# A change to a kernel

A Trainium2 kernel in raw Bass. Each change is traced through the code before it is run; then its result is given, and at the end why.

## The inputs

The reference program's inputs, by name, type and shape:

~~~text
x: int32 [64, 256]
L0_tok_embed_weight: float32 [68, 128]
L0_attn_attention_weights: float32 [128, 128]
L0_ffn_router_w: float32 [128, 8]
L0_ffn_w1: float32 [8, 128, 512]
L0_ffn_b1: float32 [8, 512]
L0_ffn_w2: float32 [8, 512, 128]
L0_ffn_b2: float32 [8, 128]
L0_ffn_gamma: float32 [8, 128]
L0_ffn_beta: float32 [8, 128]
L1_attn_W_in: float32 [644, 128]
L1_attn_conv_w: float32 [384, 1, 4]
L1_attn_conv_b: float32 [384]
L1_attn_A_log: float32 [4]
L1_attn_dt_bias: float32 [4]
L1_attn_D: float32 [4]
L1_attn_norm_w: float32 [256]
L1_attn_W_out: float32 [128, 256]
L1_ffn_W1: float32 [128, 128]
L1_ffn_b1: float32 [128]
L1_ffn_W2: float32 [128, 128]
L1_ffn_b2: float32 [128]
~~~

## The kernel

This version passes the check below. Parts that the changes do not touch are left out, as marked.

~~~python
from contextlib import ExitStack
import concourse.bass as bass
from concourse import mybir
F32 = mybir.dt.float32
F32R = mybir.dt.float32r
U8 = mybir.dt.uint8
I32 = mybir.dt.int32
U32 = mybir.dt.uint32
ALU = mybir.AluOpType
ACT = mybir.ActivationFunctionType
AX = mybir.AxisListType
P = 128
BANK = 512
EPS_LN = 1e-5
EPS_FFN = 1e-6
EPS_RMS = 1e-5
def lm_tower(nc, x, emb, attn_w, router_w, w1, b1, w2, b2, gamma, beta,
             W_in, conv_w, conv_b, A_log, dt_bias, Dskip, norm_w, W_out,
             tri_w1, tri_b1, tri_w2, tri_b2, out):
    B, T = x.shape
    V, D = emb.shape
    E, _, F = w1.shape
    FT = F // P
    CONV, _, TAPS = conv_w.shape
    H = A_log.shape[0]
    DI = norm_w.shape[0]
    HD = DI // H
    NS = (CONV - DI) // 2
    CB = CONV // P
    ND = 4 * H
    RR = B * V
    N2 = 2 * P
    NI = RR // N2
    NTILE = RR // P
    CH = T // P
    NCH = B * CH
    TOPK = 2
    NX = (TOPK * RR + E * (N2 - 1)) // N2
    NSL = 2 * NX
    W12 = 2 * F + FT
    W3 = F + 3 * D
    NK = RR // N2
    assert D == P and CH == 2 and RR % N2 == 0 and V < P and F % P == 0 and RR * TOPK < 1 << 20
    ctx = ExitStack()
    with ctx:
        def sb(name, shape, dt=F32):
            return ctx.enter_context(nc.sbuf_tensor(name, shape, dt))
        def sem(name):
            return ctx.enter_context(nc.semaphore(name))
        bank = [ctx.enter_context(nc.psum_tensor(f"bank{i}", [P, BANK], F32)) for i in range(8)]
        REGION = 16384 + 1920
        early = ExitStack()
        x_hi, x_lo = (early.enter_context(nc.sbuf_tensor(n, [P, 2, N2], F32R, side="right")) for n in ("x_hi", "x_lo"))
        up_w = early.enter_context(nc.sbuf_tensor("up_w", [P, 4, W12], F32R, side="right"))
        down_w = early.enter_context(nc.sbuf_tensor("down_w", [P, 4, W3], F32, side="right"))
        region = [early.enter_context(nc.sbuf_tensor("early", [P, REGION - 4 * N2 - 4 * (W12 + W3)], F32, side="right"))]
        xrow_r = up_w[:, :, 0:2 * D].rearrange("p q (j d) -> p q j d", j=2)
        place = [0]
        def phase():
            place[0] = 0
        def take(shape, dt=F32):
            size = 1
            for s in shape[1:]:
                size *= s
            view = region[0][0:shape[0], place[0]:place[0] + size]
            place[0] += size
            assert place[0] <= region[0].shape[1], place[0]
            if dt != F32:
                view = view.bitcast(dt)
            if len(shape) > 2:
                axes = "abcd"[:len(shape) - 1]
                view = view.rearrange(f"p ({' '.join(axes)}) -> p {' '.join(axes)}",
                                      **dict(zip(axes[1:], shape[2:])))
            return view
        ident = sb("ident", [P, P])
        upper = sb("upper", [P, P])
        later = sb("later", [P, P])
        later_r = ctx.enter_context(nc.sbuf_tensor("later_r", [P, P], F32R))
        mean_w = sb("mean_w", [P, P])
        vocab = sb("vocab", [V, 1])
        experts8 = sb("experts8", [P, E])
        rev8 = sb("rev8", [P, E])
        half_pow = sb("half_pow", [P, 1])
        eps_ln = sb("eps_ln", [P, 1])
        eps_ffn = sb("eps_ffn", [P, 1])
        onehot = sb("onehot", [V, B, T], U8)
        hT = sb("hT", [P, RR])
        xT = sb("xT", [P, RR])
        arena = sb("arena", [P, NCH * P])
        up_t = arena[:, 0:E * W12].rearrange("p (e w) -> p e w", e=E)
        down_t = arena[:, E * W12:E * (W12 + W3)].rearrange("p (e w) -> p e w", e=E)
        RAW = E * W12
        tok_r = x_hi[0:B, 0, :]
        sel_r = x_hi[0:B, 1, 0:B]
        h3 = arena[:, :]
        region_first = region[0]
        region[0] = xT
        phase()
        emb_sb = take([V, D])
        attn_sb = take([D, D])
        router_sb = sb("router_sb", [D, E])
        b1_rows = take([E * FT, P])
        NZX = 2 * DI + 2 * NS
        win_rows = take([P, NZX // P, D])
        windt_rows = take([H, D])
        win_T = sb("win_T", [D, NZX])
        windt_T = sb("windt_T", [D, H])
# ... lines 108 to 113 left out
        upper_r = ctx.enter_context(nc.sbuf_tensor("upper_r", [P, P], F32R))
        dt_all = ctx.enter_context(nc.sbuf_tensor("dt_all", [V, B, ND], F32R))
# ... lines 116 to 124 left out
        trib2_bc = sb("trib2_bc", [P, P])
        counts = sb("counts", [V, B])
        rden = sb("rden", [V, B])
        lne = take([V, D])
        lneT = take([D, V])
        projT = take([D, V])
        tanh_s = take([V, V])
        expT = take([V, V])
        stat = sb("stat", [P, 16])
        GA = 4
        weighted = take([V, 2, GA, D])
        embc = take([V, D])
        ssq = take([V, 4, GA])
        sdv_h = take([V, 4, GA])
        rstd_h = take([V, 4, GA])
        spare = down_w[0:V, :, :].rearrange("v q w -> v (q w)")[:, 0:7 * GA * D].rearrange("v (q j d) -> v q j d", q=7, j=GA)
        h1rows, crows = spare[:, 0:4], spare[:, 4:7]
        tok_i = take([B, T], I32)
        region[0] = region_first
        phase()
        logits = take([P, NK * 2, E])
        top_v = take([P, TOPK, NTILE])
        first = take([P, TOPK, NTILE])
        score = take([P, 2, NTILE, E])
        gdiff = take([P, NTILE])
        gexp = take([P, NTILE])
        pick = take([P, TOPK, NTILE, E])
        pos = take([P, TOPK, 3, NTILE])
        kept = place[0]
        w1_sb = take([P, E, F])
        csq = take([V, 2, GA, D])
        xrows = take([V, 4, GA, D])
        unused = csq.rearrange("v s j d -> v (s j d)").rearrange("v (n t) -> v n t", t=T)
        count_tile = take([P, NX])
        count_lo = take([P, P])
        count_hi = take([P, NSL])
        row_id = take([P, NTILE])
        place[0] = kept
        mask, placed, prod = (take([P, NTILE, E]) for _ in range(3))
        total, cum, carry = (take([P, E, NTILE]) for _ in range(3))
        tiles_more = take([P, E, RR // N2])
        tiles_of = take([P, 4, E])
        tile_past = take([P, NX, E - 1])
        tile_e = take([P, NX])
        HOT = 8
        lo_hot = [x.rearrange("p s n -> p (s n)").rearrange("p (q w) -> p q w", w=P) for x in (x_hi, x_lo)]
        hi_hot = take([P, HOT, NSL])
        hi_row = up_w[:, 0, 0:HOT * NSL].rearrange("p (q w) -> p q w", w=NSL)
        count256 = sb("count256", [P, RR // N2])
        gates = sb("gates", [P, NTILE, TOPK])
        pos_u = sb("pos_u", [P, TOPK, NTILE], U32)
        slot_row = sb("slot_row", [P, NSL], U32)
        tile_ei = sb("tile_ei", [P, NX], I32)
        xd = nc.dram_tensor("xd", [RR, D], F32, kind="Internal").ap()
        hd = nc.dram_tensor("hd", [RR, D], F32, kind="Internal").ap()
        sd = nc.dram_tensor("sd", [RR, 3 * D], F32, kind="Internal").ap()
        yd = nc.dram_tensor("yd", [NX * N2, D], F32, kind="Internal").ap()
# ... lines 182 to 186 left out
        yrow = take([P, 4, 2, D])
        hid = take([P, 2, FT, N2])
        bns = take([P, 2, 2, 6])
        agg = take([P, 2, 2, 2])
        sdv = take([P, 2, 2])
        rsd = take([P, 2, 2])
        place[0] = NTILE * D
        yg = take([P, 4, TOPK, D])
        x2 = take([P, 2, D])
# ... lines 196 to 201 left out
        def rounded(name, shape):
            return ctx.enter_context(nc.sbuf_tensor(name, shape, F32R, side="right"))
# ... lines 204 to 208 left out
        LATE = REGION - 4 * T - 12 * D - 2 * CH * ND - 2 * CH * H * P
        region[0] = ctx.enter_context(nc.sbuf_tensor("late", [P, LATE], F32, side="right"))
# ... lines 211 to 243 left out
        TD = 4
        phase()
        NT = NCH // TD
# ... lines 247 to 259 left out
        S = {n: sem(n) for n in names}
        class Chain:
            def __init__(self, eng, name):
                self.eng, self.sem, self.base, self.n = eng, S[name], 0, 0
            def start(self, base):
                self.base, self.n = base, 0
            def link(self, ins):
                self.n += 1
                ins.then_inc(self.sem, 1)
                self.eng.wait_ge(self.sem, self.base + self.n)
        def bc_rows(ap, n):
            return ap.unsqueeze(0).to_broadcast([n] + list(ap.shape))
        def turn(m, r, lag):
            return m + (r - lag) // 4
        def rolling(eng, step, count, body, depth, first=0):
            first = max(first, -(-depth // body))
            full = count // body
            for k in range(first * body):
                step(k // body, k % body, lambda lag: k >= lag)
            with eng.Fori(first, full) as m:
                for r in range(body):
                    step(m, r, lambda lag: True)
            for k in range(full * body, count + depth):
                step(k // body, k % body, lambda lag: k - lag < count)
        def wait_past(eng, name, value):
            if not (isinstance(value, int) and value <= 0):
                eng.wait_ge(S[name], value)
        def held(eng, value):
            return value if isinstance(value, int) else eng.snap(value)
        TAPS_LEFT = TAPS - 1
        COUNT_DVE = B // 2 - 12
        COUNT_ACT = range(COUNT_DVE)
        N_ATT, N_ROUT, N_FFN = 2, 13 + CH + CB, 3 + E
        ROWS_BEFORE = [32 * (B // GA // 4) for q in range(4)]
        ROWS_STORED = [ROWS_BEFORE[q] + 32 * ((NTILE + 3 - q) // 4) for q in range(4)]
        block = ctx.enter_context(nc.Block())
        @block.sync
        def _(sp):
            sp.dma_start(tok_i, x).then_inc(S["tok_ld"], 16)
            att = [(emb_sb[:, :], emb), (attn_sb[:, :], attn_w)]
            for dst, src in att:
                sp.dma_start(dst, src).then_inc(S["ld_att"], 16)
            sp.dma_start(w1_sb, w1.rearrange("e d f -> d e f")).then_inc(S["ld_w1"], 16)
            rout = [(router_sb[:, :], router_w), (b1_rows[:, :], b1.rearrange("e (c p) -> (e c) p", p=P)),
                    (win_rows[:, :, :], W_in[0:NZX, :].rearrange("(c p) d -> p c d", p=P)),
                    (windt_rows[:, :], W_in[NZX:NZX + H, :]),
                    (wout_rows[:, :], W_out), (tri1_rows[:, :], tri_w1), (tri2_rows[:, :], tri_w2),
                    (normw_rows, norm_w.rearrange("(c p) -> c p", p=P)),
                    (tap_col[:, :, :], conv_w.rearrange("(c p) o k -> p c (o k)", p=P)),
                    (alog_bc[:, :], bc_rows(A_log, P)), (dtb_bc[:, :], bc_rows(dt_bias, V)),
                    (trib1_col[:, :], tri_b1.unsqueeze(1)), (trib2_bc[:, :], bc_rows(tri_b2, P))]
            rout += [(d_bc[:, c, :], bc_rows(Dskip, P)) for c in range(CH)]
            rout += [(bias_col[:, c:c + 1], conv_b[c * P:(c + 1) * P].unsqueeze(1)) for c in range(CB)]
            for dst, src in rout:
                sp.dma_start(dst, src).then_inc(S["ld_rout"], 16)
            for n, src in enumerate((b2, gamma, beta)):
                sp.dma_start(down_t[:, :, F + n * D:F + (n + 1) * D], bc_rows(src, P)).then_inc(S["ld_ffn"], 16)
            for e in range(E):
                sp.dma_start(down_t[:, e, 0:F].rearrange("p (c d) -> p c d", d=D),
                             w2[e].rearrange("(c p) d -> p c d", p=P)).then_inc(S["ld_ffn"], 16)
            for k in range(B // GA + 1):
                q, p = k % 4, (k - 1) % 4
                if k < B // GA:
                    sp.wait_ge(S["at_h"], k + 1)
                    sp.dma_start(hd.rearrange("(b v) d -> v b d", v=V)[:, k * GA:(k + 1) * GA, :], h1rows[:, q]).then_inc(S[f"row_st{q}"], 16)
                if k >= 1:
                    sp.wait_ge(S["at_x"], k)
                    sp.dma_start(xd.rearrange("(b v) d -> v b d", v=V)[:, (k - 1) * GA:k * GA, :], xrows[:, p]).then_inc(S[f"row_st{p}"], 16)
            def expert_weights(m, r, k):
                e = sp.value_load(tile_ei[0:1, bass.ds(k, 1)], min_val=0, max_val=E - 1)
                wait_past(sp, "f_relu", 2 * (k - 3))
                sp.dma_start(up_w[:, r:r + 1, :].bitcast(F32), up_t[:, bass.ds(e, 1), :]).then_inc(S[f"ring{r}"], 16)
                wait_past(sp, "f_y", k - 3)
                sp.dma_start(down_w[:, r:r + 1, :], down_t[:, bass.ds(e, 1), :]).then_inc(S[f"ld_d{r}"], 16)
            def expert_sp(m, r, valid):
                k = 4 * m + r
                if valid(0):
                    expert_weights(m, r, k)
                if isinstance(m, int) and k == 3:
                    for q in range(4):
                        sp.wait_ge(S[f"row_st{q}"], ROWS_BEFORE[q])
                    sp.dma_start(hrows, hd.rearrange("(n p) d -> p n d", p=P)).then_inc(S["ld_h"], 16)
                if valid(4):
                    sp.wait_ge(S["f_y"], k - 3)
                    sp.dma_start(yd.rearrange("(n p) d -> p n d", p=P)[:, bass.ds(2 * (k - 4), 2), :], yrow[:, r]).then_inc(
                        S[f"st{r}"], 16)
            sp.wait_ge(S["ld_ffn"], 16 * N_FFN)
            sp.wait_ge(S["w1_cut"], 2)
            sp.wait_ge(S["x_slot"], 1)
# ... lines 349 to 351 left out
            def combine_sp(m, r, valid):
                k = 4 * m + r
                if valid(3):
                    q = (r - 3) % 4
                    rows = sd.rearrange("(n p) d -> p n d", p=P)[:, bass.ds(k - 3, 1), :]
                    sp.wait_ge(S["x_slot"], 1)
                    sp.wait_ge(S["n_lo"], NX + k - 2)
                    sp.dma_start(rows[:, :, 0:2 * D], xrow_r[:, q:q + 1].rearrange("p a j d -> p a (j d)").bitcast(F32)).then_inc(
                        S[f"row_st{q}"], 16)
                    sp.dma_start(rows[:, :, 2 * D:3 * D], h2[:, q:q + 1, :]).then_inc(S[f"row_st{q}"], 16)
            rolling(sp, combine_sp, NTILE, 4, 3)
            def sequence_sp(m, r, valid):
                k = 4 * m + r
                if valid(2):
                    s = (r - 2) % 2
                    sp.wait_ge(S["k_s"], k - 1)
                    sp.dma_start(cz[0:NS, s, :], sbc[NS:2 * NS, s, :]).then_inc(S[f"cz{s}"], 16)
                if valid(0):
                    sp.wait_ge(S["s_dt"], 1)
                    wait_past(sp, "k_hg", k - 3)
                    sp.dma_start(rows_r[:, r:r + 1, :].bitcast(F32), sd.rearrange("(b v) d -> v b d", v=V)[:, bass.ds(k, 1), :]).then_inc(
                        S[f"ring{r}"], 16)
            for q in range(4):
                sp.wait_ge(S[f"row_st{q}"], ROWS_STORED[q])
            sp.wait_ge(S["s_dt"], 1)
            rolling(sp, sequence_sp, B, 4, 2)
            rows = out.rearrange("b (c p) d -> p (b c) d", p=P)
            with sp.Fori(1, NT // 4 + 1) as m:
                for q in range(4):
                    sp.wait_ge(S["m_fin"], 4 * m - 3 + q)
                    sp.dma_start(rows[:, bass.ds(4 * TD * m - (4 - q) * TD, TD), :], fin[:, q]).then_inc(S[f"st{q}"], 16)
            for q in range(4):
                sp.wait_ge(S[f"st{q}"], 16 * (NT // 4 + (NX + 3 - q) // 4))
        @block.gpsimd
        def _(pool):
# ... lines 387 to 409 left out
            for t, n, scale, per in ((count256, RR // N2, N2, 0), (count_tile, NX, 1, 0), (count_lo, P, 1, 0),
                                     (count_hi, NSL, 1, 0), (row_id, NTILE, P, 1)):
                g.iota(t[:, :], pattern=[[scale, n]], base=-RR // 2 if t is row_id else 0, channel_multiplier=per,
                       allow_small_or_imprecise_dtypes=True).then_inc(S["const_ok"], 1)
            pool.wait_ge(S["ld_w1"], 16)
            g.tensor_copy(up_t[:, :, 0:F].bitcast(F32R), w1_sb).then_inc(S["w1_cut"], 1)
            pool.wait_ge(S["w1_cut"], 1)
            g.tensor_tensor(up_t[:, :, F:2 * F].bitcast(F32R), w1_sb, up_t[:, :, 0:F], ALU.subtract).then_inc(S["w1_cut"], 1)
            pool.wait_ge(S["e_ln"], 1)
            for k in range(B // GA):
                q, s, c = k % 4, k % 2, k % 3
                pool.wait_ge(S["at_c"], k + 1)
                wait_past(pool, "at_ss", k - 1)
                g.tensor_tensor(csq[:, s], crows[:, c], crows[:, c], ALU.mult).then_inc(S["at_sq"], 1)
                wait_past(pool, f"row_st{q}", 32 * (k // 4))
                g.tensor_tensor(h1rows[:, q].rearrange("v j d -> v (j d)"), crows[:, c].rearrange("v j d -> v (j d)"),
                                stat[0:V, 6:7].to_broadcast([V, GA * D]), ALU.add).then_inc(S["at_h"], 1)
            def gather(dst, src, rows, sem):
                g.indirect_dma_start(out=dst, out_offset=None, in_=src,
                                     in_offset=bass.IndirectOffsetOnAxis(ap=rows, axis=0)).then_inc(S[sem], 16)
            for q in range(4):
                pool.wait_ge(S[f"row_st{q}"], ROWS_BEFORE[q])
            pool.wait_ge(S["x_slot"], 1)
            for i in range(NX + 2):
                if i < NX:
                    wait_past(pool, "f_tr", i - 3)
                    wait_past(pool, "f_xb", i - 3)
                    for j in range(2):
                        gather(xg[:, i % 4, j, :], xd, slot_row[:, 2 * i + j:2 * i + j + 1], f"ga{i % 4}")
                k = i - 2
                if k >= 0:
                    pool.wait_ge(S[f"ga{k % 4}"], 32 * (k // 4 + 1))
                    pool.wait_ge(S[f"ld_d{k % 4}"], 16 * (k // 4 + 1))
                    wait_past(pool, "n_sum", k - 1)
                    g.tensor_tensor(xb[:, k % 2].rearrange("p (j d) -> p j d", d=D), xg[:, k % 4],
                                    down_w[:, k % 4, F:F + D].unsqueeze(1).to_broadcast([P, 2, D]), ALU.add).then_inc(S["f_xb"], 1)
            for q in range(4):
                pool.wait_ge(S[f"st{q}"], 16 * ((NX + 3 - q) // 4))
            for n in range(NTILE):
                pool.wait_ge(S["n_sum"], NX + max(n - 3, 0))
                for j in range(TOPK):
                    gather(yg[:, n % 4, j, :], yd, pos_u[:, j, n:n + 1], f"ga{n % 4}")
            pool.wait_ge(S["s_dt"], 1)
            for q in range(4):
                pool.wait_ge(S[f"row_st{q}"], ROWS_STORED[q])
            pool.wait_ge(S["ld_rout"], 16 * N_ROUT)
            g.memset(cz, 0.0).then_inc(S["zero_ok"], 1)
            g.tensor_copy(later_r[:, :], later[:, :])
            g.tensor_copy(upper_r[:, :], upper[:, :]).then_inc(S["zero_ok"], 1)
            def heads(ap):
                return ap.rearrange("p c (h d) -> p (c h) d", h=H)
            def over_heads(ap):
                return ap.rearrange("p c h -> p (c h)").unsqueeze(2).to_broadcast([P, CH * H, HD])
            def step(m, r, valid):
                k = 4 * m + r
# ... lines 465 to 469 left out
                if valid(0):
# ... lines 471 to 476 left out
                    for part, masks in enumerate((amask_hi, amask_lo)):
                        g.affine_select(out=masks[:, 0], in_=steps[:, 0, part * H:(part + 1) * H].unsqueeze(2).to_broadcast([P, H, P]),
                                        compare_op=ALU.is_ge, fill=0.0, base=0, pattern=[[0, H], [1, P]],
                                        channel_multiplier=-1).then_inc(S["k_mask"], 1)
                if valid(3):
                    i, s, q = k - 3, (r - 3) % 2, (r - 3) % 4
                    pool.wait_ge(S["k_sq"], i + 1)
                    wait_past(pool, "k_rs", i - 1)
                    g.tensor_tensor(rms[:, s, :], ssum[:, s, :], half_pow[:, :].to_broadcast([P, CH]), ALU.pow).then_inc(S["k_pw"], 1)
                if valid(3):
                    i, s, q = k - 3, (r - 3) % 2, (r - 3) % 4
                    pool.wait_ge(S["k_pw"], 2 * i + 1)
                    if valid(1):
                        pool.wait_ge(S["k_dec"], 2 * i + 6)
                    g.tensor_tensor(rinv[:, s, 0, :], rms[:, s, :], eps_ln[:, :].to_broadcast([P, CH]), ALU.add).then_inc(S["k_pw"], 1)
                if valid(1):
                    i, s, q = k - 1, (r - 1) % 2, (r - 1) % 4
# ... lines 494 to 503 left out
                if valid(1):
                    i, s, q = k - 1, (r - 1) % 2, (r - 1) % 4
                    pool.wait_ge(S["k_ms"], i + 1)
                    wait_past(pool, "k_xtl", i - 1)
                    g.tensor_tensor(edge0[:, s, :], decay[:, s, 0, :, P - 1], upper[:, P - 1:P].to_broadcast([P, H]), ALU.mult).then_inc(S["k_e0"], 1)
                if valid(1):
                    i, s, q = k - 1, (r - 1) % 2, (r - 1) % 4
# ... lines 511 to 515 left out
                if valid(1):
# ... lines 517 to 520 left out
                    g.tensor_tensor(xtail[:, :].rearrange("p (h d) -> p h d", h=H), xdt[:, 0, :].rearrange("p (h d) -> p h d", h=H),
                                    edge0[:, s, :].unsqueeze(2).to_broadcast([P, H, HD]), ALU.mult).then_inc(S["k_xtl"], 1)
                if valid(0):
                    i, s, q = k - 0, r % 2, r % 4
# ... lines 525 to 535 left out
            def mlp_pool(m, r, valid):
                k = 4 * m + r
                if valid(0):
                    now = k - 3 if isinstance(k, int) else pool.snap(k - 3)
                    pool.wait_ge(S["k_fin"], B)
                    wait_past(pool, "m_fin", now)
                    g.tensor_tensor(res[:, r], h3[:, bass.ds(k * TD * P, TD * P)].rearrange("p (c d) -> p c d", d=D),
                                    trib2_bc[:, :].unsqueeze(1).to_broadcast([P, TD, D]), ALU.add).then_inc(S["m_res"], 1)
            rolling(pool, mlp_pool, NT, 4, 3)
        @block.tensor
        def _(pe):
# ... lines 547 to 557 left out
            for n in range(B // 2):
# ... lines 559 to 562 left out
                if n == 23:
# ... lines 564 to 574 left out
                    t.transpose(bank[2][:, P:2 * P], tri2_rows[:, :], ident[:, :])
                    t.transpose(bank[2][:, 2 * P:2 * P + E * FT], b1_rows[:, :], ident[0:E * FT, 0:E * FT]).then_inc(S["w_tr"], 1)
            pe.wait_ge(S["e_exp"], 1)
            pe.wait_ge(S["e_cnt"], 1)
# ... lines 579 to 581 left out
            def logits_of(k):
                pe.wait_ge(S["at_s"], k + 1)
                for n in range(k * GA * V // P, (k + 1) * GA * V // P):
                    last = mm(bank[0][:, n * E:(n + 1) * E], hT[:, n * P:(n + 1) * P], router_sb[:, :], start=True, stop=True)
                last.then_inc(S["r_lg"], 1)
# ... lines 587 to 605 left out
            for c in range(NTILE * TOPK // 4):
# ... lines 607 to 609 left out
                    last = mm(bank[4][:, 0:NSL], lo_hot[c % 2][:, j, :], hi_row[:, q % HOT, :],
                              start=(q == 0), stop=(q == NTILE * TOPK - 1))
                last.then_inc(S["x_hotu"], 1)
            def up(t, s, count):
                pe.wait_ge(S["n_lo"], t + 1)
                pe.wait_ge(S[f"ring{s}"], 16 * (count + 1))
                for hb in range(FT // 2):
                    wait_past(pe, "f_relu", 2 * (t - 2) + hb + 1)
                    u = bank[2 * (s % 2) + hb]
                    for f in range(2):
                        ft = 2 * hb + f
                        for n, (w, rows) in enumerate(((0, x_hi), (0, x_lo), (F, x_hi))):
                            last = mm(u[:, f * N2:(f + 1) * N2], up_w[:, s, w + ft * P:w + (ft + 1) * P], rows[:, s % 2, :],
                                      start=(n == 0), stop=(n == 2))
                    last.then_inc(S["f_up"], 1)
            def down(t, s, count):
                pe.wait_ge(S["f_relu"], 2 * t + 2)
                pe.wait_ge(S[f"ld_d{s}"], 16 * (count + 1))
                wait_past(pe, "n_sum", t - 1)
                for j in range(2):
                    for ft in range(FT):
                        last = mm(bank[4 + s % 2][:, j * D:(j + 1) * D], hid[:, s % 2, ft, j * P:(j + 1) * P],
                                  down_w[:, s, ft * D:(ft + 1) * D], start=(ft == 0), stop=(ft == FT - 1))
                last.then_inc(S["f_dn"], 1)
            def expert_pe(m, r, valid):
                k = 4 * m + r
                if valid(0):
                    pe.wait_ge(S[f"ga{r}"], 32 * (m + 1))
                    wait_past(pe, "n_lo", k - 1)
                    for j in range(2):
                        last = t.transpose(bank[6 + r % 2][:, j * P:(j + 1) * P], xg[:, r, j, :], ident[:, :])
                    last.then_inc(S["f_tr"], 1)
                if valid(1):
                    up(k - 1, (r - 1) % 4, turn(m, r, 1))
                if valid(2):
                    down(k - 2, (r - 2) % 4, turn(m, r, 2))
            pe.wait_ge(S["x_slot"], 1)
            rolling(pe, expert_pe, NX, 4, 2)
            def combine_pe(m, r, valid):
                k = 4 * m + r
                if valid(2):
                    pe.wait_ge(S["g_x"], k - 1)
                    wait_past(pe, "g_cx", k - 3)
                    t.transpose(bank[r % 2][:, 0:P], x2[:, r % 2, :], ident[:, :]).then_inc(S["g_tx"], 1)
            rolling(pe, combine_pe, NTILE, 4, 2)
            pe.wait_ge(S["g_cx"], NTILE)
            for b in range(B):
                last = mm(bank[4][0:V, b * H:(b + 1) * H], xT[:, b * V:(b + 1) * V], windt_T[:, :], start=True, stop=True)
            last.then_inc(S["s_raw"], 1)
            P_X, P_BC, Z, SEG, Y, TURN, SC, OUT = bank
            def step(m, r, valid):
                k = 4 * m + r
                if valid(4):
# ... lines 663 to 691 left out
                if valid(1):
# ... lines 693 to 702 left out
                    for c in range(CH):
                        last = mm(P_BC[:, T + P + c * ND:T + P + (c + 1) * ND], hot_r[:, q, c * P:(c + 1) * P],
                                  dt_all[:, bass.ds(i, 1), :].rearrange("v a n -> v (a n)"), start=True, stop=True)
                    last.then_inc(S["k_dtp"], 1)
                if valid(2):
# ... lines 708 to 844 left out
        def _(act):
# ... lines 846 to 873 left out
            def expert_act(m, r, valid):
# ... lines 875 to 879 left out
                for hb in range(FT // 2):
# ... lines 881 to 890 left out
                    if valid(3) and hb == 0:
                        s = (r - 3) % 2
                        act.wait_ge(S["n_var"], k - 2)
                        a.activation(sdv[:, s, :], agg[:, s, :, 1], ACT.Sqrt, bias=eps_ffn[:, :]).then_inc(S["n_sd"], 1)
            act.wait_ge(S["w_trc"], 3)
            rolling(act, expert_act, NX, 4, 3)
            def combine_act(m, r, valid):
# ... lines 898 to 901 left out
                if valid(1):
                    q = (r - 1) % 4
                    act.wait_ge(S["g_x"], k)
                    wait_past(act, f"row_st{q}", ROWS_BEFORE[q] + 32 * turn(m, r, 1))
                    a.copy(xrow_r[:, q, 0, :], x2[:, (r - 1) % 2, :]).then_inc(S["n_hi"], 1)
                if valid(3):
                    act.wait_ge(S["g_tx"], k - 2)
                    a.copy(xT[:, bass.ds((k - 3) * P, P)], bank[(r - 3) % 2][:, 0:P]).then_inc(S["g_cx"], 1)
            rolling(act, combine_act, NTILE, 4, 3)
            act.wait_ge(S["ld_rout"], 16 * N_ROUT)
# ... lines 912 to 916 left out
            P_X, P_BC, Z, SEG, Y, TURN, SC, OUT = bank
            def step(m, r, valid):
# ... lines 919 to 973 left out
                if valid(0):
                    i, s, q = k - 0, r % 2, r % 4
                    wait_past(act, "k_hg", i - 3)
                    a.copy(hot_r[:, q, :], onehot[:, bass.ds(i, 1), :].rearrange("v a t -> v (a t)")).then_inc(S["k_hot"], 1)
                if valid(3):
                    i, s, q = k - 3, (r - 3) % 2, (r - 3) % 4
# ... lines 980 to 1012 left out
            def mlp_act(m, r, valid):
                k = 4 * m + r
                if valid(1):
                    q = (r - 1) % 2
                    act.wait_ge(S["m_xt"], k)
                    wait_past(act, "m_1", k - 2)
                    a.copy(xnT[:, q, :], bank[q][:, :]).then_inc(S["m_xtc"], 1)
                if valid(2):
                    act.wait_ge(S["m_1"], k - 1)
                    wait_past(act, "m_2", k - 3)
                    a.activation(gel[:, r % 2, :], bank[2 + r % 2][:, :], ACT.Gelu, bias=trib1_col[:, :]).then_inc(S["m_gel"], 1)
            rolling(act, mlp_act, NT, 4, 3)
        @block.vector
        def _(dve):
# ... lines 1027 to 1031 left out
            link(v.bn_aggr(stat[0:V, 6:8], stat[0:V, 0:6]))
            v.tensor_scalar(stat[0:V, 8:9], stat[0:V, 7:8], EPS_LN, None, ALU.add).then_inc(S["e_var"], 1)
            v.tensor_scalar(embc[:, :], emb_sb[:, :], stat[0:V, 6:7], None, ALU.subtract)
            dve.wait_ge(S["e_sd"], 1)
# ... lines 1036 to 1066 left out
            v.tensor_tensor(tri2_T[:, :], bank[2][:, P:2 * P], upper[:, :], ALU.mult)
            v.tensor_copy(up_t[:, :, 2 * F:W12], bank[2][:, 2 * P:2 * P + E * FT].rearrange("p (e c) -> p e c", e=E)).then_inc(S["w_trc"], 1)
            dve.wait_ge(S["e_rden"], 1)
            for k in range(B // GA + 2):
# ... lines 1071 to 1085 left out
                if k >= 2:
                    dve.wait_ge(S["at_rs"], k - 1)
                    wait_past(dve, f"row_st{q}", 32 * ((k - 2) // 4))
                    wait_past(dve, "at_t", k - 5)
                    v.tensor_tensor(xrows[:, q], crows[:, (k - 2) % 3], rstd_h[:, q, :].unsqueeze(2).to_broadcast([V, GA, D]), ALU.mult).then_inc(S["at_x"], 1)
            def each(ap):
                return ap.unsqueeze(2).to_broadcast([P, NTILE, E])
# ... lines 1093 to 1108 left out
            dve.wait_ge(S["r_ge"], 1)
            link(v.tensor_scalar(gates[:, :, 1], gexp[:, :], 1.0, None, ALU.add))
            v.memset(carry[:, :, 0:1], 0.0)
            link(v.reciprocal(gates[:, :, 0], gates[:, :, 1]))
            link(v.tensor_tensor(gates[:, :, 1], gexp[:, :], gates[:, :, 0], ALU.mult))
            def flat(ap):
                return ap.rearrange("p e n -> p (e n)")
            dve.wait_ge(S["x_cnt"], 1)
            link(v.tensor_scalar(total, bank[1][:, 0:NTILE * E].rearrange("p (n e) -> p e n", e=E), float(P), None, ALU.mult))
            link(v.tensor_tensor_scan(flat(cum), flat(carry), flat(total), 0.0, ALU.mult, ALU.add))
            link(v.tensor_tensor(tiles_more, cum[:, :, NTILE - 1:NTILE].to_broadcast([P, E, RR // N2]),
                                 count256[:, :].unsqueeze(1).to_broadcast([P, E, RR // N2]), ALU.is_gt))
            link(v.tensor_reduce(tiles_of[:, 0], tiles_more, AX.X, ALU.add))
            link(v.tensor_tensor_scan(tiles_of[:, 1], tiles_of[:, 3], tiles_of[:, 0], 0.0, ALU.mult, ALU.add))
            v.tensor_tensor(tile_past, count_tile.unsqueeze(2).to_broadcast([P, NX, E - 1]),
                            tiles_of[:, 1, 0:E - 1].unsqueeze(1).to_broadcast([P, NX, E - 1]), ALU.is_ge)
            link(v.tensor_tensor(tiles_of[:, 2], tiles_of[:, 1], tiles_of[:, 0], ALU.subtract))
            link(v.tensor_scalar(tiles_of[:, 2], tiles_of[:, 2], float(N2), -1.0, ALU.mult, ALU.add))
            link(v.tensor_reduce(tile_e, tile_past, AX.X, ALU.add))
            v.tensor_copy(tile_ei[:, :], tile_e)
            link(v.tensor_tensor(cum, cum, total, ALU.subtract))
            link(v.tensor_tensor(cum, cum, tiles_of[:, 2].unsqueeze(2).to_broadcast([P, E, NTILE]), ALU.add))
            link(v.tensor_tensor(placed, bank[0][:, 0:NTILE * E].rearrange("p (n e) -> p n e", e=E), cum.rearrange("p e n -> p n e"), ALU.add))
            for s in range(TOPK):
# ... lines 1133 to 1138 left out
            for c in range(NTILE // 2):
                o, n = 4 * (c % 2), 2 * c
                def four(ap, width):
                    return ap.rearrange("p (s n) w -> p s n w", s=TOPK) if width is None else ap.unsqueeze(3).to_broadcast([P, TOPK, 2, width])
                wait_past(dve, "x_hotu", c - 1)
                v.tensor_tensor(four(lo_hot[c % 2], None), count_lo.unsqueeze(1).unsqueeze(1).to_broadcast([P, TOPK, 2, P]),
                                four(pos[:, :, 2, n:n + 2], P), ALU.is_equal)
                v.tensor_tensor(four(hi_hot[:, o:o + 4, :], None), count_hi.unsqueeze(1).unsqueeze(1).to_broadcast([P, TOPK, 2, NSL]),
                                four(pos[:, :, 1, n:n + 2], NSL), ALU.is_equal).then_inc(S["x_hit"], 1)
                dve.wait_ge(S["x_hit"], c + 1)
                v.tensor_tensor(four(hi_row[:, o:o + 4, :], None), four(hi_hot[:, o:o + 4, :], None),
                                row_id[:, n:n + 2].unsqueeze(1).unsqueeze(3).to_broadcast([P, TOPK, 2, NSL]), ALU.mult).then_inc(S["x_hot"], 1)
            dve.wait_ge(S["x_hotu"], NTILE * TOPK // 4)
            v.tensor_scalar(slot_row[:, :], bank[4][:, 0:NSL], float(RR // 2), None, ALU.add).then_inc(S["x_slot"], 1)
            def expert_dve(m, r, valid):
                k = 4 * m + r
                if valid(0):
                    dve.wait_ge(S["n_hi"], k + 1)
                    v.tensor_tensor(x_lo[:, r % 2, :], bank[6 + r % 2][:, 0:N2], x_hi[:, r % 2, :].bitcast(F32), ALU.subtract).then_inc(S["n_lo"], 1)
                if valid(3):
                    q, s = (r - 3) % 4, (r - 3) % 2
                    dve.wait_ge(S["n_sd"], k - 2)
                    v.reciprocal(rsd[:, s, :], sdv[:, s, :])
                    for j in range(2):
                        rows = pre[:, s, j * D:(j + 1) * D]
                        last = v.scalar_tensor_tensor(out=rows, in0=rows, scalar=agg[:, s, j, 0:1], in1=down_w[:, q, F + D:F + 2 * D],
                                                      op0=ALU.subtract, op1=ALU.mult)
                    last.then_inc(S["f_ug"], 1)
                    wait_past(dve, f"st{q}", 16 * turn(m, r, 3))
                    dve.wait_ge(S["f_ug"], k - 2)
                    for j in range(2):
                        last = v.scalar_tensor_tensor(out=yrow[:, q, j, :], in0=pre[:, s, j * D:(j + 1) * D], scalar=rsd[:, s, j:j + 1],
                                                      in1=down_w[:, q, F + 2 * D:F + 3 * D], op0=ALU.mult, op1=ALU.add)
                    last.then_inc(S["f_y"], 1)
                if valid(2):
                    s = r % 2
                    dve.wait_ge(S["f_dn"], k - 1)
                    dve.wait_ge(S["f_xb"], k - 1)
                    v.tensor_tensor(pre[:, s], bank[4 + s][:, 0:N2], xb[:, s], ALU.add).then_inc(S["n_sum"], 1)
                    dve.wait_ge(S["n_sum"], k - 1)
                    for j in range(2):
                        last = v.bn_stats(bns[:, s, j, :], pre[:, s, j * D:(j + 1) * D])
                    last.then_inc(S["n_bn"], 1)
                    dve.wait_ge(S["x_slot"], 1)
                    dve.wait_ge(S["n_bn"], k - 1)
                    for j in range(2):
                        last = v.bn_aggr(agg[:, s, j, :], bns[:, s, j, :])
                    last.then_inc(S["n_var"], 1)
            rolling(dve, expert_dve, NX, 4, 3)
            def combine_dve(m, r, valid):
                k = 4 * m + r
                if valid(1):
# ... lines 1191 to 1193 left out
                    wait_past(dve, "g_tx", k - 2)
                    dve.wait_ge(S["n_hi"], NX + k - 2 if not isinstance(k, int) else NX + max(k - 2, 0))
                    dve.wait_ge(S["n_rs"], k)
                    v.tensor_scalar(x2[:, s, :], h2[:, (r - 1) % 4, :], g_agg[:, s, 0:1], g_rs[:, s:s + 1], ALU.subtract, ALU.mult).then_inc(S["g_x"], 1)
                if valid(0):
                    s = r % 2
                    dve.wait_ge(S[f"ga{r}"], 32 * (m + 1 + (NX + 3 - r) // 4))
                    wait_past(dve, f"row_st{r}", ROWS_BEFORE[r] + 32 * m)
                    v.scalar_tensor_tensor(out=h2[:, r, :], in0=yg[:, r, 0, :], scalar=gates[:, bass.ds(k, 1), 0], in1=hrows[:, bass.ds(k, 1), :].rearrange("p a d -> p (a d)"),
                                           op0=ALU.mult, op1=ALU.add).then_inc(S["g_ha"], 1)
                    dve.wait_ge(S["g_ha"], k + 1)
                    v.scalar_tensor_tensor(out=h2[:, r, :], in0=yg[:, r, 1, :], scalar=gates[:, bass.ds(k, 1), 1], in1=h2[:, r, :],
                                           op0=ALU.mult, op1=ALU.add).then_inc(S["n_sum"], 1)
                    dve.wait_ge(S["n_sum"], NX + k + 1)
# ... lines 1208 to 1217 left out
            dve.wait_ge(S["s_l"], 1)
            link(v.tensor_scalar(a_neg[:, :], a_neg[:, :], -1.0, None, ALU.mult))
            dve.wait_ge(S["s_raw"], 1)
            link(v.tensor_tensor(dt_t[:, 0, :].rearrange("p (b h) -> p b h", h=H), bank[4][0:V, 0:B * H].rearrange("p (b h) -> p b h", h=H),
                                 dtb_bc[:, :].unsqueeze(1).to_broadcast([V, B, H]), ALU.add))
            link(v.tensor_scalar(dt_t[:, 2, :], dt_t[:, 0, :], -1.0, None, ALU.mult))
            v.tensor_tensor(dt_t[:, 1, :], dt_t[:, 0, :], dt_t[:, 2, :], ALU.max).then_inc(S["s_v"], 1)
            dve.wait_ge(S["s_e"], 1)
            v.tensor_scalar(dt_t[:, 2, :], dt_t[:, 1, :], 1.0, None, ALU.add).then_inc(S["s_v"], 1)
            dve.wait_ge(S["s_v"], 2)
            link(v.tensor_scalar(dt_t[:, 3, :], dt_t[:, 2, :], 1.0, None, ALU.subtract))
            dve.wait_ge(S["s_l"], 2)
            link(v.tensor_scalar(dt_t[:, 2, :], dt_t[:, 3, :], 0.0, None, ALU.is_equal))
# ... lines 1231 to 1242 left out
            P_X, P_BC, Z, SEG, Y, TURN, SC, OUT = bank
# ... lines 1244 to 1368 left out
_INS = ['x', 'L0_tok_embed_weight', 'L0_attn_attention_weights', 'L0_ffn_router_w', 'L0_ffn_w1', 'L0_ffn_b1',
# ... lines 1370 to 1372 left out
def kernel(**inputs):
# ... lines 1374 to 1379 left out
    for name in _INS:
        a = _np.ascontiguousarray(inputs[name])
        arrays[f"in_{name}"] = a
        args.append(nc.dram_tensor(f"in_{name}", a.shape, _mybir.dt.from_np(a.dtype), kind="ExternalInput").ap())
    b, t = inputs['x'].shape
    d = inputs['L0_tok_embed_weight'].shape[1]
    out = nc.dram_tensor("out", (b, t, d), _mybir.dt.float32, kind="ExternalOutput").ap()
# ... lines 1387 to 1390 left out
~~~

## The check

Each version is built for the chip and then run in the instruction-level simulator with its race detector on. The run must end, and the outputs must be finite and agree with the reference within bounds. A version can fail by a data race, a semaphore race, a deadlock, NaN or inf, wrong values, a read of memory that it has not written, or a refusal by the build. The simulator fills memory that was never written with NaN and refuses most reads of bytes that still belong to an earlier tile.

## Change 1, to the kernel above

~~~diff
--- before.py
+++ after.py
@@ -38,7 +38,7 @@
     NX = (TOPK * RR + E * (N2 - 1)) // N2
     NSL = 2 * NX
     W12 = 2 * F + FT
-    W3 = F + 3 * D
+    W3 = 3 * D
     NK = RR // N2
     assert D == P and CH == 2 and RR % N2 == 0 and V < P and F % P == 0 and RR * TOPK < 1 << 20
     ctx = ExitStack()
@@ -88,8 +88,8 @@
         xT = sb("xT", [P, RR])
         arena = sb("arena", [P, NCH * P])
         up_t = arena[:, 0:E * W12].rearrange("p (e w) -> p e w", e=E)
-        down_t = arena[:, E * W12:E * (W12 + W3)].rearrange("p (e w) -> p e w", e=E)
-        RAW = E * W12
+        norm_t = arena[:, E * W12:E * (W12 + W3)].rearrange("p (e w) -> p e w", e=E)
+        down_t = arena[:, E * (W12 + W3):E * (W12 + W3 + F)].rearrange("p (e w) -> p e w", e=E)
         tok_r = x_hi[0:B, 0, :]
         sel_r = x_hi[0:B, 1, 0:B]
         h3 = arena[:, :]
@@ -137,8 +137,6 @@
         ssq = take([V, 4, GA])
         sdv_h = take([V, 4, GA])
         rstd_h = take([V, 4, GA])
-        spare = down_w[0:V, :, :].rearrange("v q w -> v (q w)")[:, 0:7 * GA * D].rearrange("v (q j d) -> v q j d", q=7, j=GA)
-        h1rows, crows = spare[:, 0:4], spare[:, 4:7]
         tok_i = take([B, T], I32)
         region[0] = region_first
         phase()
@@ -151,7 +149,9 @@
         pick = take([P, TOPK, NTILE, E])
         pos = take([P, TOPK, 3, NTILE])
         kept = place[0]
-        w1_sb = take([P, E, F])
+        w1_sb = up_t[:, :, F:2 * F]
+        h1rows = take([V, 4, GA, D])
+        crows = take([V, 3, GA, D])
         csq = take([V, 2, GA, D])
         xrows = take([V, 4, GA, D])
         unused = csq.rearrange("v s j d -> v (s j d)").rearrange("v (n t) -> v n t", t=T)
@@ -313,7 +313,7 @@
             for dst, src in rout:
                 sp.dma_start(dst, src).then_inc(S["ld_rout"], 16)
             for n, src in enumerate((b2, gamma, beta)):
-                sp.dma_start(down_t[:, :, F + n * D:F + (n + 1) * D], bc_rows(src, P)).then_inc(S["ld_ffn"], 16)
+                sp.dma_start(norm_t[:, :, n * D:(n + 1) * D], bc_rows(src, P)).then_inc(S["ld_ffn"], 16)
             for e in range(E):
                 sp.dma_start(down_t[:, e, 0:F].rearrange("p (c d) -> p c d", d=D),
                              w2[e].rearrange("(c p) d -> p c d", p=P)).then_inc(S["ld_ffn"], 16)
@@ -330,7 +330,7 @@
                 wait_past(sp, "f_relu", 2 * (k - 3))
                 sp.dma_start(up_w[:, r:r + 1, :].bitcast(F32), up_t[:, bass.ds(e, 1), :]).then_inc(S[f"ring{r}"], 16)
                 wait_past(sp, "f_y", k - 3)
-                sp.dma_start(down_w[:, r:r + 1, :], down_t[:, bass.ds(e, 1), :]).then_inc(S[f"ld_d{r}"], 16)
+                sp.dma_start(down_w[:, r:r + 1, :], norm_t[:, bass.ds(e, 1), :]).then_inc(S[f"ld_d{r}"], 16)
             def expert_sp(m, r, valid):
                 k = 4 * m + r
                 if valid(0):
@@ -442,7 +442,7 @@
                     pool.wait_ge(S[f"ld_d{k % 4}"], 16 * (k // 4 + 1))
                     wait_past(pool, "n_sum", k - 1)
                     g.tensor_tensor(xb[:, k % 2].rearrange("p (j d) -> p j d", d=D), xg[:, k % 4],
-                                    down_w[:, k % 4, F:F + D].unsqueeze(1).to_broadcast([P, 2, D]), ALU.add).then_inc(S["f_xb"], 1)
+                                    down_w[:, k % 4, 0:D].unsqueeze(1).to_broadcast([P, 2, D]), ALU.add).then_inc(S["f_xb"], 1)
             for q in range(4):
                 pool.wait_ge(S[f"st{q}"], 16 * ((NX + 3 - q) // 4))
             for n in range(NTILE):
@@ -622,17 +622,17 @@
                             last = mm(u[:, f * N2:(f + 1) * N2], up_w[:, s, w + ft * P:w + (ft + 1) * P], rows[:, s % 2, :],
                                       start=(n == 0), stop=(n == 2))
                     last.then_inc(S["f_up"], 1)
-            def down(t, s, count):
+            def down(t, s, e):
                 pe.wait_ge(S["f_relu"], 2 * t + 2)
-                pe.wait_ge(S[f"ld_d{s}"], 16 * (count + 1))
                 wait_past(pe, "n_sum", t - 1)
                 for j in range(2):
                     for ft in range(FT):
                         last = mm(bank[4 + s % 2][:, j * D:(j + 1) * D], hid[:, s % 2, ft, j * P:(j + 1) * P],
-                                  down_w[:, s, ft * D:(ft + 1) * D], start=(ft == 0), stop=(ft == FT - 1))
+                                  down_t[:, bass.ds(e, 1), ft * D:(ft + 1) * D].rearrange("p a c -> p (a c)"), start=(ft == 0), stop=(ft == FT - 1))
                 last.then_inc(S["f_dn"], 1)
             def expert_pe(m, r, valid):
                 k = 4 * m + r
+                down_e = pe.value_load(tile_ei[0:1, bass.ds(k - 2, 1)], min_val=0, max_val=E - 1) if valid(2) else None
                 if valid(0):
                     pe.wait_ge(S[f"ga{r}"], 32 * (m + 1))
                     wait_past(pe, "n_lo", k - 1)
@@ -642,8 +642,9 @@
                 if valid(1):
                     up(k - 1, (r - 1) % 4, turn(m, r, 1))
                 if valid(2):
-                    down(k - 2, (r - 2) % 4, turn(m, r, 2))
+                    down(k - 2, (r - 2) % 4, down_e)
             pe.wait_ge(S["x_slot"], 1)
+            pe.wait_ge(S["ld_ffn"], 16 * N_FFN)
             rolling(pe, expert_pe, NX, 4, 2)
             def combine_pe(m, r, valid):
                 k = 4 * m + r
@@ -1158,17 +1159,18 @@
                 if valid(3):
                     q, s = (r - 3) % 4, (r - 3) % 2
                     dve.wait_ge(S["n_sd"], k - 2)
+                    dve.wait_ge(S[f"ld_d{q}"], 16 * (turn(m, r, 3) + 1))
                     v.reciprocal(rsd[:, s, :], sdv[:, s, :])
                     for j in range(2):
                         rows = pre[:, s, j * D:(j + 1) * D]
-                        last = v.scalar_tensor_tensor(out=rows, in0=rows, scalar=agg[:, s, j, 0:1], in1=down_w[:, q, F + D:F + 2 * D],
+                        last = v.scalar_tensor_tensor(out=rows, in0=rows, scalar=agg[:, s, j, 0:1], in1=down_w[:, q, D:2 * D],
                                                       op0=ALU.subtract, op1=ALU.mult)
                     last.then_inc(S["f_ug"], 1)
                     wait_past(dve, f"st{q}", 16 * turn(m, r, 3))
                     dve.wait_ge(S["f_ug"], k - 2)
                     for j in range(2):
                         last = v.scalar_tensor_tensor(out=yrow[:, q, j, :], in0=pre[:, s, j * D:(j + 1) * D], scalar=rsd[:, s, j:j + 1],
-                                                      in1=down_w[:, q, F + 2 * D:F + 3 * D], op0=ALU.mult, op1=ALU.add)
+                                                      in1=down_w[:, q, 2 * D:3 * D], op0=ALU.mult, op1=ALU.add)
                     last.then_inc(S["f_y"], 1)
                 if valid(2):
                     s = r % 2
~~~

### Trace

1. The diff, in order.
   - W3 falls from F+3D to 3D, so `down_w` becomes [P, 4, 3D] and the "early" region grows by 4F words.
   - The arena tail splits into `norm_t` and `down_t`; `RAW` goes.
   - `spare`, which put `h1rows` and `crows` inside `down_w`, goes.
   - `w1_sb` becomes `up_t[:, :, F:2 * F]`; `h1rows` and `crows` are taken from the region right after `kept`.
   - b2, gamma and beta load into `norm_t`.
   - The ring DMA copies `norm_t` rows into `down_w`.
   - GpSimd reads bias columns 0:D.
   - PE `down` drops its `ld_d` wait and reads `down_t` at a register index from a new `value_load`; a `ld_ffn` wait is added ahead of the loop.
   - DVE gains a `ld_d` wait and reads columns D:2D and 2D:3D.

2. Arena split. The old total was E·(W12+F+3D). The new one is E·W12 + E·3D + E·F, the same. `norm_t` spans [E·W12, E·(W12+W3)) and `down_t` starts where it ends, with width E·F. The loader writes `down_t[:, e, 0:F]`, and F is now its full row. No overlap and no growth. `RAW` has no other printed use.

3. `w1_sb` inside `up_t`. The load waits for nothing, and no printed earlier writer touches those columns. GpSimd waits `ld_w1` 16, copies F:2F into 0:F, increments `w1_cut`, waits 1, then subtracts in place into F:2F. Input and output have the same address and step, and the second instruction is held until the first completes. The DVE bias copy writes 2F:W12, which is disjoint. SP waits `w1_cut` 2 before it reads `up_t`. This closes.

4. PE reads of `down_t`. `pe.wait_ge(S["ld_ffn"], 16 * N_FFN)`, with N_FFN = 3+E, covers all 3+E loads. `tile_ei` is written on DVE before linked instructions that precede the `x_slot` increment, and PE waits `x_slot` 1 before `rolling`. At k=2 the load reads index 0; in a middle turn m=3, r=1 it reads index 11; at the last k=NX+1 it reads NX-1. The slice is [P, 1, D] flattened to [P, D], an SBUF moving operand of the same dtype as before. Legal on the printed evidence.

5. Ring of `down_w`. DVE consumes tile k-3 with q=(r-3)%4 and waits 16·(turn+1). For k=3, q=0 and the wait is 16; for k=7, q=0 and the wait is 32. SP refills the slot for tile k only after `f_y` reaches k-3, which means tile k-4 is done. GpSimd's read of that tile precedes `f_xb`, then `n_sum`, then `f_y`. The removed PE wait guarded bytes that PE no longer reads there. This closes.

6. New places of `h1rows` and `crows`. After `kept`, the first layout is now h1rows (4·GA·D = 2048 words), crows (1536), csq (1024), xrows (2048). Then `place[0] = kept` restarts, and mask, placed, prod, total, cum, carry and the rest lie on the same bytes. Before the change, the first bytes after `kept` were `w1_sb`, E·F words. So the routing scratch now lies on `h1rows`. Does anything order its DVE writes behind the last users of `h1rows`?

7. Sizes, as far as the lines allow. `bank[0][:, 0:NTILE * E]` lies in one 512-word bank, so NTILE·E ≤ 512. Each of the six arrays is NTILE·E words. `total` begins at 3·NTILE·E, at most 1536, which is inside the 2048 words of `h1rows`. With NTILE·E = 384, for instance, `total` occupies 1152 to 1536, inside slot q=2 (1024 to 1536). With 256 it occupies 768 to 1024, inside slot q=1. `mask` at offset 0 is always inside slot 0. The overlap therefore exists whatever the exact shape; `h1rows` uses partitions 0 to V-1, and the scratch uses all P.

8. Readers of `h1rows`. SP waits `at_h` k+1 and starts `dma_start(hd..., h1rows[:, q])`, which adds 16 to `row_st{q}`. The `xrows` store adds another 16. With R = B/GA/4 rounds per slot, the last round of each slot completes when `row_st{q}` reaches 32·R, which is ROWS_BEFORE. Taking B=64 as an example, R=4, and stores k=12 to 15 complete at 128.

9. DVE's waits before the scratch. In its loop it has `wait_past(dve, f"row_st{q}", 32 * ((k - 2) // 4))`. For k-2 = 0 the value is 0 and the wait is skipped; for k-2 = 7 it is 32; for the last four, k-2 = 12 to 15, it is 96. That covers stores of rounds 0 to 2. The store of `h1rows` in round 3 takes the semaphore from 96 toward 128, and no printed DVE line waits for that before `total`, `carry` and `cum` are written.

10. Could another semaphore imply it? `r_lg` follows `at_s` and `hT` on PE, and `x_cnt` and `r_ge` follow routing compute. On printed lines these come from on-chip data, not from the `hd` store. Waits on ROWS_BEFORE are in GpSimd, just before its `x_slot` wait and the gathers, and in SP at k == 3 of the expert loop. Both follow the scratch, and `x_slot` itself is produced by DVE after it. Their passing gives DVE nothing earlier.

11. Does SP's order help? SP issues the h1 store of k and then waits `at_x` for the earlier group, but issue is not completion. The Trainium skill on DMA engines says that only the full semaphore increment shows that the data has landed, and that queue order does not stand in for it. The DMA's read of `h1rows` is therefore unordered with DVE's write, even when SP issued it long before. SP may also issue the store late: its `at_h` wait needs only GpSimd, and no printed DVE line waits on `at_h` for the last group.

12. Partly left-out lines (DVE 1071 to 1085 and 1093 to 1108) could hold a further wait. They are unchanged. The scratch formerly shared its first E·F words with `w1_sb`, a hazard that calls for `w1_cut` rather than a full `row_st`. The printed lines show no wait for the last round.

13. `crows` under the same overlay. Its last readers are DVE itself and GpSimd (csq, h1rows); the GpSimd reads would need `at_h` or `at_sq`, partly unseen. This is secondary. Its space is no issue: 4F words come free and E·F leave the region, against 3584 added.

14. Ranking. The fault shown by the printed lines is DVE's routing scratch written over `h1rows` while the last round of `hd` stores may still be reading it. In most real timings the store may finish first, so values may look right, but the race detector judges ordering. A corrupted `hd` row would be a later consequence. The new PE load, the in-place cut and the ring closed. The forecast is a data race on the last `h1rows` slots.

Verdict before the run: it fails with a data race (chance of passing: 17 in 100).

### Result

The version failed with a data race.

~~~text
RaceCondition: Single-core race (core 0)
WRITE(early) without proper synchronization with prior op READ(early) that updates row_st2 to 112, but this WRITE only waited on row_st2 >= 96. The prior op is SDMA packets on HWDGE queue of SP (qSPDynamicHW) engines 0,1,2,3 (#60 on engine 0).
Prior Instruction I-140 :  SP DMACopy wait:S[at_h]>=15 out=[dt.float32@hd_set+487424:[[128, 68], [8704, 4], [1, 128]]] in=[dt.float32@early_set+2792:[[11632, 68], [128, 4], [1, 128]]] queue=qSPDynamicHW mode=Copy oob_is_err=True cce_op=AluOpType.bypass single_packet=False ant_dge_precooked=True  update:S[row_st2]+=16
Current Instruction I-6393 : DVE Memset out=[dt.float32@early_set+3128:[[11632, 128], [1, 272]]] mode=Const constant=1065353216 
~~~

## Trying a fix

Step 9 found this fault. The message's prior READ is the k=14 `hd` store from `h1rows` slot 2 (112, offset 2792); the WRITE at 3128, 272 words, matches `carry` inside it, with only 96 awaited. DVE needs `ROWS_BEFORE` (128) on all four slots before its scratch.

~~~diff
--- before.py
+++ after.py
@@ -1090,4 +1090,6 @@
                     wait_past(dve, "at_t", k - 5)
                     v.tensor_tensor(xrows[:, q], crows[:, (k - 2) % 3], rstd_h[:, q, :].unsqueeze(2).to_broadcast([V, GA, D]), ALU.mult).then_inc(S["at_x"], 1)
+            for q in range(4):
+                dve.wait_ge(S[f"row_st{q}"], ROWS_BEFORE[q])
             def each(ap):
                 return ap.unsqueeze(2).to_broadcast([P, NTILE, E])
~~~

A count of 128 per slot needs every `h1rows` and `xrows` store. The last h1 store waits for `at_h` 16, so the GpSimd reads of `crows` are covered too. The stores need only work issued before the new waits, so no cycle appears. The memset likely lies in the left-out lines after `def each`; if it lies earlier, the race stays. A later fault around the new PE reads could still have been hidden. Chance of passing: 79 in 100.

The patched version passed the check.

The run confirms that the wait for 128 on each slot closes the race; it was not run on a chip. It cures the fault and keeps the whole change. It gives up the overlap of the routing scratch with the last stores, the `xrows` stores included since they share the semaphores. Placing the waits before `def each` rested on where a left-out memset stands, and the pass bears that out. The text before the run puts `carry` inside slot 2, but only its start lies there: it covers words 3128 to 3400, slot 2 ends at 3304, and its last 96 words lie in slot 3.

## Why change 1 failed

A compute engine's write over the source of a DMA issued from SP must be ordered, by its own wait or through another engine's, behind the full count that this DMA posts, or that a later DMA of the same queue on the same DMA engines posts; a lower count of its semaphore, enough for reusing a slot, does not by itself order it. The message gives both counts. Before the change `h1rows` lay in `down_w`, and all the scratch lay on `w1_sb`.

On a chip the store could read 1.0 into `hd`: the Trainium skill on DMA lets only the full semaphore count prove completion. The delay makes this possible, not certain; not run.

The trace in hindsight. Steps 6 to 9 decided it: the overlay, and a DVE wait that ends one round early. The array size is 272 words, where step 7 used 384 and 256 as examples.

Step 12 is false in "shared its first E·F words with `w1_sb`": E·F is 4096 and the whole scratch is 2784 words, so all of it lay there. Step 10's "Both follow the scratch" holds for SP's waits, which come after its `x_slot` wait, but GpSimd's stand before its `x_slot` wait and nothing orders them behind the scratch. The step's conclusion stands, since no printed DVE wait ahead of the scratch depends on them. The result settles step 12's doubt: no hidden wait covered the last round.

Step 13's `crows` overlap was real, 736 words of it. In the patched version the same waits cover GpSimd's reads there, because SP issues the last `hd` store only after `at_h` reaches 16.

To carry over. When a buffer that a DMA store issued from SP reads is moved into memory that a reset allocation cursor hands out again, check that a later compute write is ordered behind the last round's full semaphore count, or that of a later DMA of the same queue on the same DMA engines, by its own wait or through another engine's, and not just behind the count used for slot reuse.
